# A change to a kernel

A Trainium2 kernel in raw Bass. Each change is traced through the code before it is run; then its result is given, and at the end why.

## The inputs

From the reference program:

~~~python
kernel_name = 'mk_recurrent_d2_jaxref_r4_1934f0'
~~~

The reference program's inputs, by name, type and shape:

~~~text
L0_attn_x: float32 [8, 512, 256]
L0_attn_w_qkv: float32 [768, 256]
L0_attn_w_out: float32 [256, 256]
L0_ffn_w_gate: int32 [768, 256]
L0_ffn_w_up: int32 [768, 256]
L0_ffn_w_down: int32 [256, 768]
L1_attn_in_proj_w: float32 [256, 768]
L1_attn_in_proj_b: float32 [768]
L1_attn_short_w: float32 [256, 1, 3]
L1_attn_short_b: float32 [256]
L1_attn_fw1: float32 [1, 64]
L1_attn_fb1: float32 [64]
L1_attn_fw2: float32 [64, 128]
L1_attn_fb2: float32 [128]
L1_attn_fw3: float32 [128, 512]
L1_attn_fb3: float32 [512]
L1_attn_out_w: float32 [256, 256]
L1_attn_out_b: float32 [256]
L1_ffn_wg1: float32 [256, 64]
L1_ffn_bg1: float32 [64]
L1_ffn_wg2: float32 [64, 40]
L1_ffn_bg2: float32 [40]
L1_ffn_We: float32 [20, 256, 256]
L1_ffn_be: float32 [20, 256]
~~~

## The kernel

This version passes the check below. Parts that the changes do not touch are left out, as marked.

~~~python
import math
import numpy as np
import concourse.bass as bass
from concourse import mybir
from contextlib import ExitStack
F32 = mybir.dt.float32
F32R = mybir.dt.float32r
F16 = mybir.dt.float16
I32 = mybir.dt.int32
U32 = mybir.dt.uint32
ALU = mybir.AluOpType
ACT = mybir.ActivationFunctionType
AX = mybir.AxisListType
P = 128
B, T, C = 8, 512, 256
NT = T // P
CC = C // P
NH, HD = 16, 16
NG, GH = 4, 4
# ... lines 20 to 25 left out
KH = 64
KP = 48
KM = 50
HG = 64
NE, TOPK = 20, 2
NBLK = B * T * TOPK // P + NE
FQ = 512
NQ = FQ // P
# ... lines 34 to 39 left out
def at_least(eng, sem, value):
    if isinstance(value, int) and value <= 0:
        return
    eng.wait_ge(sem, value)
def program(nc, x, wqkvT, woutT, wguT, wdT, wg1, bg1, wg2, bg2, winT, bin_, short, wo2, bo2, fw1, fb1, fw2, fb2,
# ... lines 45 to 52 left out
    with ctx:
# ... lines 54 to 64 left out
        def share(*tensors):
            made, off = [], cursor[0]
# ... lines 67 to 70 left out
        ident = keep("ident", [P, P])
# ... lines 72 to 96 left out
        Mparts = keep("Mparts", [P, 2, 2, 2, NT], F32R)
        mrow = keep("mrow", [2 * GH * NT, P])
# ... lines 99 to 129 left out
        PS = ctx.enter_context(nc.psum_tensor("PS", [P, 8, T], F32))
        def f(ap):
            return ap.bitcast(F32)
        w_in = sem("w_in"); w_ms = sem("w_ms"); w_hi = sem("w_hi"); w_done = sem("w_done")
        with nc.Block() as block:
            @block.sync
            def _(sp):
# ... lines 137 to 139 left out
                sp.dma_start(ident[:, :], ident_c).then_inc(w_in, 16)
# ... lines 141 to 147 left out
            def _(pool):
                made = 0
                def done(ins):
                    nonlocal made
                    made += 1
                    ins.then_inc(w_ms, 1)
                    pool.wait_ge(w_ms, made)
# ... lines 155 to 175 left out
            def _(dve):
                dve.memset(zeros[:, :], 0.0)
                dve.wait_ge(w_in, 16 * 9)
                for n, (w, src) in enumerate(((Wqkv, st_qkv), (Wout, st_out), (Wg1, st_g1))):
                    dve.wait_ge(w_hi, n + 1)
                    dve.tensor_tensor(w[:, LO, :, :], src[:, :, :], f(w[:, HI, :, :]), ALU.subtract)
                dve.tensor_copy(Wgu[:, :, :], st_gu[:, :, :]).then_inc(w_done, 1)
        names = """x_in ln_var ln_std ln_done tx xnT_hi xnT_lo qk_ps qk_hi qk_lo v_ps v_sb
            gu_ps silu_sb h32_sb h_hi h_lo h_lo_last down_ps g_sb ln2_var ln2_std ln2_done t2 xn2T_hi xn2T_lo hg_ps hg_sb
            lg_ps lg_in lge_sb x1_out xn2_out xn2T_out xres_in unit maxed m_parts mt mrow_sb m_in st_ps
            exped masked pv ot_sb otr rinv_sb on_sb ont ont_hi ont_lo op y_sb x1_sb step slots_clear"""
        S = {n: sem("s_" + n) for n in names.split()}
        UNITS = ((3, (0,), 512), (3, (1,), 512), (2, (0,), 384), (2, (1,), 384),
                 (1, (0, 1), 256), (0, (0, 1), 128))
        NU = len(UNITS)
        BANK = (0, 2, 4, 6, 4, 6)
# ... lines 192 to 205 stand in the diff
        S["stack_in"] = [sem(f"s_stack_in{g}") for g in range(NG)]
        S["spilt"] = [sem(f"s_spilt{m}") for m in range(2)]
        STACKED = 16 * 12
        def up_to(b):
            return min(b, B) if isinstance(b, int) else b
        with nc.Block() as block:
            @block.sync
            def _(sp):
# ... lines 214 to 216 left out
                def spill(b):
                    for g in range(NG):
                        at_least(sp, S["stack_in"][g], STACKED * b)
                    for m, (src, n) in enumerate(((qhl, 0), (khl, 1), (qhl, 0), (khl, 1))):
                        sp.wait_ge(S["qk_lo"], 4 * b + m + 1)
                        sp.dma_start(qk_parts[n, m // 2], f(src[:, m // 2, :, :])).then_inc(S["spilt"][m // 2], 16)
                def stack(b, g):
# ... lines 224 to 226 left out
                    for n, (dst, parts) in enumerate(((qs, Q_PARTS), (ks, K_PARTS))):
                        for blk, part in enumerate(parts):
                            for half in range(2):
                                src = qk_parts[n, g // 2, 64 * (g % 2):64 * (g % 2) + 64, part, :].rearrange(
                                    "(m h d) t -> h d m t", h=2, d=HD)
                                at = KH * half + HD * blk
# ... lines 233 to 247 left out
                def rows_of_maxima(b, g):
                    sp.wait_ge(S["mrow_sb"], NG * b + g + 1)
                    for half in range(2):
                        at = KH * half + KP
                        sp.dma_start(f(qs[at:at + 2, 2 * g:2 * g + 2, :]),
                                     mrow[16 * half:16 * half + 16, :]).then_inc(S["m_in"], 16)
# ... lines 254 to 287 left out
            def _(pe):
# ... lines 289 to 302 left out
                def project_qk(b, tiles):
                    for m in tiles:
# ... lines 305 to 308 left out
                        if m >= 2:
                            pe.wait_ge(S["qk_lo"], 4 * b + m - 1)
# ... lines 311 to 314 left out
                def project_v(b, tiles):
                    for t in tiles:
                        if t == 0:
                            at_least(pe, S["exped"], 48 * b)
                        if t == 2:
                            at_least(pe, S["ot_sb"], NG * b)
# ... lines 321 to 325 left out
                def gate_up(b, tiles, halves=range(2)):
                    for i in tiles:
                        bank = BANK[i]
                        gate_first = halves[0] == 0
# ... lines 330 to 336 stand in the diff
                            pe.wait_ge(S["xnT_lo"], b + 1)
                        elif i == 2:
                            at_least(pe, S["exped"], 48 * b)
                        elif i == 3:
                            pe.wait_ge(S["v_sb"], 2 * (b + 1))
                        elif i >= 4:
                            pe.wait_ge(S["h32_sb"], NF * b + i - 1)
                        for half in halves:
                            o = FF * half + P * i
                            last = split_products(PS[:, bank + half, :],
                                                  lambda i_, c: Wgu[:, c, o:o + P],
                                                  lambda j, c: xnT[:, j, c, :], pairs=((HI, HI), (HI, LO)))
                            last.then_inc(S["gu_ps"], 1)
                def down(b, first):
                    for t in range(NT):
                        if t == 2 and not first:
                            route_transposes(b - 1)
                        if t == 0:
                            at_least(pe, S["ont_lo"], b)
                            if isinstance(b, int) and b == 0:
                                pe.wait_ge(S["qk_lo"], 4)
                        for i in range(NF):
# ... lines 359 to 364 left out
                            for part in (HI, LO):
                                ins = pe.matmul(PS[:, t // 2, C * (t % 2):C * (t % 2) + C],
                                                 h[:, i, part, P * t:P * t + P], Wd[:, i, :],
                                                 start=(i == 0 and part == HI), stop=(i == NF - 1 and part == LO))
                        if t % 2:
                            ins.then_inc(S["down_ps"], 1)
                def route_transposes(b):
                    pe.wait_ge(S["ln2_done"], NT * (b + 1))
                    pe.wait_ge(S["y_sb"], 2 * (b + 1))
                    for c in range(CC):
                        for t in range(NT):
                            last = pe.transpose(PS[:, 2 + c, P * t:P * t + P], xn2[:, t, P * c:P * c + P],
                                                ident[:, :])
# ... lines 378 to 383 left out
                def route_logits(b):
                    pe.wait_ge(S["hg_sb"], b + 1)
# ... lines 386 to 389 left out
                def unit(b, g, u):
                    slot = slot_of(g, u)
                    if u == 0:
                        pe.wait_ge(S["stack_in"][g], STACKED * (b + 1))
                    if g == 0 and u == 0:
                        at_least(pe, S["xn2T_lo"], b)
# ... lines 396 to 409 stand in the diff
                    for n, pr in enumerate(pairs):
                        for half in range(2):
                            at = rows_of(half, KP)
                            pe.matmul(PS[:, slot + half, width * n:width * n + keys],
                                      qs[at, 2 * g + pr, P * qt:P * qt + P], ks[at, 2 * g + pr, 0:keys],
                                      start=n == 0, stop=False, skip_group_check=True)
                    for h_ in range(2):
                        for half in range(2):
                            at = rows_of(half, KH)
                            diagonal = PS[:, slot + half, :].rearrange("p (n k) -> p n k", n=len(pairs))[
                                :, :, keys - P + KH * h_:keys - P + KH * h_ + KH]
                            last = pe.matmul(diagonal, maskT[h_][at, :],
                                             eye64[at, :].unsqueeze(1).to_broadcast([KH, len(pairs), KH]),
# ... lines 423 to 432 stand in the diff
                        pe.wait_ge(S["xnT_lo"], up_to(b + 2))
                        pe.wait_ge(S["h32_sb"], NF * (b + 1))
                        at_least(pe, S["hg_sb"], b)
                    if step == 0:
                        pe.wait_ge(S["m_in"], 32 * (NG * b + g + 1))
                    for half in range(2):
                        fill = fill_of(pair, n, half)
                        if fill >= 3:
                            pe.wait_ge(S["exped"], 48 * b + fill - 2)
                        at = rows_of(half, KM)
                        for kt, col in FILLS[n]:
                            last = pe.matmul(PS[:, bank_of(fill), col:col + T - P * kt],
# ... lines 445 to 476 stand in the diff
                            pe.wait_ge(S["ot_sb"], NG * (b + 1))
                            pe.wait_ge(S["mrow_sb"], NG * (b + 1))
                            if not last:
                                pe.wait_ge(S["h32_sb"], NF * (b + 1) + 2)
                        for g in range(NG):
                            last = pe.transpose(PS[:, qt, P * g:P * g + P], OT[:, g, P * qt:P * qt + P], ident[:, :])
                        last.then_inc(S["otr"], 1)
                def output_transposes(b):
                    pe.wait_ge(S["on_sb"], NT * (b + 1))
                    for c in range(CC):
                        for t in range(NT):
                            last = pe.transpose(PS[:, c, P * t:P * t + P], On[:, t, P * c:P * c + P], ident[:, :])
# ... lines 489 to 539 left out
            def _(act):
# ... lines 541 to 552 left out
                def keep_v(b):
                    for n in range(2):
# ... lines 555 to 557 left out
                        act.activation(V[:, 2 * n:2 * n + 2, :, 0:HD].rearrange("p t h d -> p (t h) d"),
                                       PS[:, 6 + n, :].rearrange("p (x d) -> p x d", d=HD), ACT.Copy
                                       ).then_inc(S["v_sb"], 1)
                def silu_of_gate(b, i):
                    act.wait_ge(S["gu_ps"], 2 * NF * b + 2 * i + 1)
                    if i == 0:
                        at_least(act, S["pv"], NG * b - 1)
                    if i == FIRST_HALF:
                        at_least(act, S["pv"], NG * b)
                    if i >= 2:
                        act.wait_ge(S["h32_sb"], NF * b + i - 1)
                    act.activation(sil[:, i % 2, :], PS[:, BANK[i], :], ACT.Silu, scale=QSCALE
                                   ).then_inc(S["silu_sb"], 1)
# ... lines 571 to 575 left out
                def gate_of_output(b, first, last):
                    for n in range(2):
# ... lines 578 to 582 left out
                        act.activation(G[:, 2 * n:2 * n + 2, :].rearrange("p t e -> p (t e)"), PS[:, n, :],
                                       ACT.Silu, scale=QSCALE).then_inc(S["g_sb"], 1)
# ... lines 585 to 590 left out
                def route_hidden(b):
                    act.wait_ge(S["hg_ps"], b + 1)
                    act.activation(hgT[:, :], PS[:, 6, :], ACT.Gelu, bias=bg1c[:, 0:1]).then_inc(S["hg_sb"], 1)
                def route_exps(b):
                    act.wait_ge(S["lg_in"], b + 1)
                    act.activation(lge[:, :, :], lg[:, :, :], ACT.Exp).then_inc(S["lge_sb"], 1)
                def exps(b, g, step):
                    m, n = step // 3, step % 3
                    if step == 0 and g >= 2:
                        act.wait_ge(S["pv"], NG * b + g - 1)
                    if g == 0 and step == 0:
                        at_least(act, S["pv"], NG * b)
                        act.wait_ge(S["down_ps"], 2 * (b + 1))
                    for half in range(2):
                        fill = fill_of(2 * g + m, n, half)
                        width = WIDTH[n]
                        act.wait_ge(S["st_ps"], 48 * b + fill + 1)
                        act.activation(PT[:, g % 2, 2 * m + half, 512 * n:512 * n + width],
                                       PS[:, bank_of(fill), 0:width], ACT.Exp, scale=SCALE).then_inc(S["exped"], 1)
                def keep_heads(b, g):
                    act.wait_ge(S["pv"], NG * b + g + 1)
                    if g == 0:
                        for half in S["spilt"]:
                            act.wait_ge(half, 32 * up_to(b + 2))
                    act.activation(OT[:, g, :], PS[:, 7, :], ACT.Copy).then_inc(S["ot_sb"], 1)
                def attention(b, first, last):
# ... lines 617 to 630 stand in the diff
                    at_least(act, S["hg_ps"], b)
                    act.activation(OnT[:, HI, :, :], PS[:, 0:2, :], ACT.Copy).then_inc(S["ont_hi"], 1)
                def sequence(b, first=False, last=False):
                    for i in range(EARLY, NF):
                        silu_of_gate(b, i)
# ... lines 636 to 647 left out
                    if not last:
                        silu_of_gate(b + 1, 2)
# ... lines 650 to 664 left out
            def _(dve):
# ... lines 666 to 676 left out
                def norm_variance(b, norm):
# ... lines 678 to 684 left out
                    dve.tensor_scalar(ve[:, :], m_[:, :, 1], EPS, None, ALU.add).then_inc(S[var_sem], 1)
                def norm_rows(b, norm):
# ... lines 687 to 694 left out
                    for t in range(NT):
                        dve.tensor_scalar(dst[:, t, :], src[:, t, :], m_[:, t, 0:1], rs[:, t:t + 1],
                                          ALU.subtract, ALU.mult).then_inc(S[done_sem], 1)
# ... lines 698 to 705 left out
                def split_qk(b, tiles):
                    for m in tiles:
                        dve.wait_ge(S["qk_hi"], 4 * b + m + 1)
                        dst = khl if m % 2 else qhl
                        dve.tensor_tensor(dst[:, m // 2, LO, :], PS[:, m % 2, :], f(dst[:, m // 2, HI, :]),
                                          ALU.subtract).then_inc(S["qk_lo"], 1)
# ... lines 712 to 725 left out
                def route_step(b, n, ins, wait=True):
                    ins.then_inc(S["step"], 1)
                    if wait:
                        dve.wait_ge(S["step"], ROUTE_STEPS * b + n)
                def route_logits(b):
# ... lines 731 to 735 left out
                    dve.tensor_tensor(lg[:, :, :], lg[:, :, :],
                                      small[:, 0, :].unsqueeze(2).to_broadcast([P, NT, NE]),
                                      ALU.subtract).then_inc(S["lg_in"], 1)
# ... lines 739 to 754 left out
                def maxima(b, g, u):
                    slot = slot_of(g, u)
                    qt, pairs, keys = UNITS[u]
                    dve.wait_ge(S["unit"], NU * (NG * b + g) + u + 1)
                    if u == 0 and not (isinstance(b, int) and b == 0 and g == 0):
                        dve.wait_ge(S["m_parts"], NG * b + g)
                    both = PS[:, slot:slot + 2, :].rearrange("p h (n k) -> p h n k", n=len(pairs))[:, :, :, 0:keys]
# ... lines 762 to 765 left out
                    dve.tensor_reduce(out=out, in_=both, op=ALU.max, axis=AX.X, negate=True).then_inc(S["maxed"], 1)
                def parts_of_maxima(b, g):
                    dve.wait_ge(S["maxed"], NU * (NG * b + g + 1))
                    at_least(dve, S["mt"], NG * b + g)
                    dve.tensor_copy(Mparts[:, :, HI, :, :], Mneg[:, :, :, :]).then_inc(S["mhi"], 1)
                    dve.wait_ge(S["mhi"], NG * b + g + 1)
# ... lines 772 to 781 stand in the diff
                    qk_tiles = iter(range(4))
                    for u in range(2, NU + 1):
                        if not last and u != 4:
                            split_qk(b + 1, (next(qk_tiles),))
                        if u < NU:
                            maxima(b, 0, u)
                        if u == NU - 1:
# ... lines 789 to 792 left out
                def attention(b, first):
                    for g in range(1, NG):
                        for u in range(NU):
# ... lines 796 to 800 left out
                def normed_heads(b):
                    for qt in range(NT):
                        dve.wait_ge(S["otr"], NT * b + qt + 1)
                        if qt == 0:
                            for half in S["spilt"]:
                                dve.wait_ge(half, 32 * up_to(b + 2))
# ... lines 807 to 816 left out
                def residual(b):
                    for n in range(2):
                        dve.wait_ge(S["op"], 2 * b + n + 1)
                        dve.wait_ge(S["g_sb"], 2 * b + n + 1)
                        part = G[:, 2 * n:2 * n + 2, :].rearrange("p t e -> p (t e)")
                        dve.tensor_tensor(part, PS[:, 2 + n, :], part, ALU.mult).then_inc(S["y_sb"], 1)
                    dve.wait_ge(S["y_sb"], 2 * (b + 1))
                    dve.wait_ge(S["xres_in"], 16 * (b + 1))
                    dve.tensor_tensor(xres[:, :, :], xres[:, :, :], G[:, :, :], ALU.add).then_inc(S["x1_sb"], 1)
# ... lines 826 to 872 left out
            def _(pool):
# ... lines 874 to 880 left out
                def masks(b):
                    for g in range(NG):
                        for j in range(GH):
                            pool.wait_ge(S["exped"], 48 * b + fill_of(2 * g + j // 2, 2, j % 2) + 1)
# ... lines 885 to 892 left out
                            last.then_inc(S["masked"], 1)
# ... lines 894 to 915 left out
        idle_q = keep("idle_q", [P, 4])
        ramp_col = ident[:, 0:1]
# ... lines 918 to 923 left out
        HA = keep("HA", [P, 2, 2, C])
        HB = keep("HB", [P, 2, 2, C])
        HN = keep("HN", [P, 2, 2, C])
# ... lines 927 to 935 left out
        Vf = keep("Vf", [P, 2, NQ, C])
        tmp = keep("tmp", [P, 4, 2 * C])
        tmq = keep("tmq", [P, 4, 2 * C])
        Z = keep("Z", [P, 2, NQ, C])
# ... lines 940 to 966 left out
        def over_s2(name, shape, dt=F32):
            nonlocal off
# ... lines 969 to 972 left out
        before = over_s2("before", [P, P])
# ... lines 974 to 977 left out
        NTT = B * NT
        onehot = [over_s2(f"onehot{k}", [P, NTT, NE]) for k in range(TOPK)]
        cnt = over_s2("cnt", [P, NTT, NE])
        tots = [over_s2(f"tots{k}", [P, NTT, NE]) for k in range(3)]
        slot = over_s2("slot", [P, NTT, NE])
        slotf = over_s2("slotf", [P, NTT, TOPK])
# ... lines 984 to 990 stand in the diff
        def transform(pe, src, bank, done):
            for half in range(2):
                for q_ in range(NQ):
                    n = 0
# ... lines 995 to 1000 left out
                    if q_ % 2:
                        last.then_inc(done, 1)
        with nc.Block() as block:
# ... lines 1004 to 1029 left out
            def _(act):
# ... lines 1031 to 1039 left out
                act.activation(v2[:, HI, :, :], Z[:, 0, :, :], ACT.Copy).then_inc(f_hi, 1)
# ... lines 1041 to 1071 left out
            def _(dve):
                made = [0]
                def step(ins):
                    made[0] += 1
                    ins.then_inc(r_dve, 1)
                    dve.wait_ge(r_dve, made[0])
# ... lines 1078 to 1086 left out
                tiles = lambda n: PS[:, n:n + 2, 0:16 * NE].rearrange("p a (t e) -> p a t e", e=NE)
# ... lines 1088 to 1109 left out
                step(dve.tensor_tensor(slot[:, :, :], slot[:, :, :], bc_e(per[:, 5, :], NTT), ALU.add))
                step(dve.tensor_tensor(halves(slot), halves(slot), tiles(0), ALU.add))
                for k in range(TOPK):
                    step(dve.tensor_tensor(onehot[k][:, :, :], onehot[k][:, :, :], slot[:, :, :], ALU.mult))
                    step(dve.tensor_reduce(out=slotf[:, :, k], in_=onehot[k][:, :, :], op=ALU.add, axis=AX.X))
# ... lines 1115 to 1117 left out
                step(dve.tensor_reduce(out=slotcnt[:, :],
                                       in_=be_cmp[:, :, :], op=ALU.add, axis=AX.X))
                step(dve.tensor_scalar(block_expert[:, :], slotcnt[:, :], float(NE - 1), None, ALU.min))
                dve.wait_ge(f_ps, 3)
                for n in range(2):
                    last = dve.tensor_tensor(Z[:, 0, 2 * n:2 * n + 2, :], PS[:, 6 + n, :].rearrange("p (t c) -> p t c", t=2),
                                             fb3b[:, :].unsqueeze(1).to_broadcast([P, 2, C]), ALU.add)
                last.then_inc(f_cf, 1)
                dve.wait_ge(t_hi, 1)
                dve.tensor_tensor(Fwd[:, LO, :, :], st_f[:, :, :], f(Fwd[:, HI, :, :]), ALU.subtract)
                dve.wait_ge(f_hi, 1)
                dve.tensor_tensor(v2[:, LO, :, :], Z[:, 0, :, :], f(v2[:, HI, :, :]), ALU.subtract).then_inc(f_lo, 1)
# ... lines 1130 to 1136 stand in the diff
            before()
            turn(0)
            with eng.Fori(1, B - 1) as b:
                turn(b)
            turn(B - 1, last=True)
        with nc.Block() as block:
            @block.sync
            def _(sp):
                def load_T(b):
# ... lines 1146 to 1157 stand in the diff
                            load_experts(sp, n)
                turns(sp, lambda: None, turn)
            @block.tensor
            def _(pe):
                def products(out, lhs, rhs, chunks, stop=True):
                    n, last = len(PAIRS) * chunks, None
                    for c in range(chunks):
                        for i, j in PAIRS:
                            n -= 1
                            last = pe.matmul(out, lhs(i, c), rhs(j, c), start=last is None, stop=stop and n == 0,
                                             skip_group_check=not stop)
                    return last
                def project(b):
                    pe.wait_ge(U["xT_in"], 16 * (b + 1))
                    at_least(pe, U["vf_sb"], 4 * b)
# ... lines 1173 to 1188 left out
                def back_whole(b):
                    pe.wait_ge(U["z_lo"], 2 * b + 1)
# ... lines 1191 to 1194 left out
                def back_mixed(b):
                    pe.wait_ge(U["z_lo"], 2 * (b + 1))
                    for m in range(CC):
                        n = 0
                        for c in range(NQ):
                            for i, j in PAIRS:
                                n += 1
                                last = pe.matmul(PS[:, 6 + m, T // 2:T], Zs[:, i, 1, c, P * m:P * m + P],
                                                 Inv[:, j, c, 0:T // 2], start=False, stop=n == 3 * NQ,
                                                 skip_group_check=True)
                        last.then_inc(U["y_ps"], 1)
                def project_out(b, last):
                    pe.wait_ge(U["o_lo"], b + 1)
                    pe.wait_ge(U["v2_lo"], B if last else b + 2)
                    if last:
                        pe.wait_ge(U["s_sb"], 2 * b)
                    for t in range(NT):
                        ins = products(PS[:, 4 + t // 2, C * (t % 2):C * (t % 2) + C],
                                       lambda i, c: oTs[:, i, c, P * t:P * t + P], lambda j, c: Wo2[:, j, c, :], CC)
                        if t % 2:
                            ins.then_inc(U["s_ps"], 1)
# ... lines 1216 to 1231 left out
            def _(act):
# ... lines 1233 to 1249 left out
                    act.activation(v2[:, HI, :, :].rearrange("p (a t) c -> p a (t c)", a=2), PS[:, 4:6, :], ACT.Copy
                                   ).then_inc(U["v2_hi"], 1)
                def transformed(b):
                    for n in range(4):
# ... lines 1254 to 1260 stand in the diff
                    if z == 0:
# ... lines 1262 to 1269 stand in the diff
                    at_least(act, U["s_ps"], 2 * b)
                    act.activation(oTs[:, HI, :, :], o32[:, :, :], ACT.Copy).then_inc(U["o_hi"], 1)
                def before():
                    projected(0, (0, 1))
# ... lines 1274 to 1277 left out
                def turn(b, last=False):
                    split_z(b, 0)
# ... lines 1280 to 1283 left out
                    split_z(b, 1)
# ... lines 1285 to 1292 left out
            def _(dve):
# ... lines 1294 to 1307 left out
                def split_v(b):
                    dve.wait_ge(U["v2_hi"], b + 1)
                    dve.tensor_tensor(v2[:, LO, :, :].rearrange("p (a t) c -> p a (t c)", a=2), PS[:, 4:6, :],
                                      f(v2[:, HI, :, :]).rearrange("p (a t) c -> p a (t c)", a=2), ALU.subtract
                                      ).then_inc(U["v2_lo"], 1)
                def split_z(b, z):
                    dve.wait_ge(U["z_hi"], 2 * b + z + 1)
                    dve.tensor_tensor(Zs[:, LO, z, :, :], Z[:, z, :, :], f(Zs[:, HI, z, :, :]), ALU.subtract
                                      ).then_inc(U["z_lo"], 1)
                def with_filter(b):
                    made = 0
                    def step(ins):
                        nonlocal made
                        made += 1
                        ins.then_inc(U["dstep"], 1)
                    def done(n):
                        dve.wait_ge(U["dstep"], ND * b + n)
                    flat = lambda ap: ap.rearrange("p q c -> p (q c)")
# ... lines 1326 to 1356 stand in the diff
                    dve.tensor_copy(posb[:, :, :], pos[:, bass.ds(b, 1), :, :].rearrange("p o t k -> p (o t) k")
                                    ).then_inc(U["posb_sb"], 1)
                def gated(b):
                    for m in range(CC):
                        dve.wait_ge(U["y_ps"], 2 * b + m + 1)
                        if m == 0:
                            at_least(dve, U["o_lo"], b)
                            dve.wait_ge(U["vx_sb"], 4 * (b + 1))
                        dve.tensor_tensor(o32[:, m, :], PS[:, 6 + m, :], x2_of(b, m), ALU.mult).then_inc(U["o_sb"], 1)
                def split_o(b):
                    dve.wait_ge(U["o_hi"], b + 1)
                    dve.tensor_tensor(oTs[:, LO, :, :], o32[:, :, :], f(oTs[:, HI, :, :]), ALU.subtract
                                      ).then_inc(U["o_lo"], 1)
                def branch_out(b):
                    for n in range(2):
                        dve.wait_ge(U["s_ps"], 2 * b + n + 1)
                        if n == 0:
                            dve.wait_ge(U["o_sb"], 2 * (b + 1))
                        dve.tensor_tensor(s2[:, bass.ds(NT * b + 2 * n, 2), :],
                                          PS[:, 4 + n, :].rearrange("p (t c) -> p t c", t=2),
                                          bo2b[:, :].unsqueeze(1).to_broadcast([P, 2, C]), ALU.add
                                          ).then_inc(U["s_sb"], 1)
# ... lines 1379 to 1381 left out
                def turn(b, last=False):
                    with_filter(b)
# ... lines 1384 to 1388 left out
                    split_z(b, 1)
                    if not last:
                        split_v(b + 1)
                    gated(b)
                    split_o(b)
                turns(dve, before, turn)
# ... lines 1395 to 1432 stand in the diff
        cursor[0] = after_shared
        Wes = keep("Wes", [P, 2, CC, NE * C], F32R)
        RING, HALF = 6, 3
        xb = keep("xb", [P, RING, C])
# ... lines 1437 to 1466 left out
        W = {n: sem("e_" + n + "_of") for n in "tr hi lo out kept".split()}
# ... lines 1468 to 1473 left out
        with nc.Block() as block:
# ... lines 1475 to 1488 left out
            def _(pe):
# ... lines 1490 to 1497 left out
                def turn(i, last=False):
                    for u in range(RING):
# ... lines 1500 to 1505 left out
                        for c in range(CC):
                            for a, z in PAIRS:
                                ins = pe.matmul(PS[:, HALF + u % HALF, 0:C], xbT[:, u, a, c, :],
                                                Wes[:, z, c, bass.ds(expert * C, C)], start=n == 0, stop=n == 5)
                                n += 1
                        ins.then_inc(W["out"], 1)
# ... lines 1512 to 1525 left out
            def _(dve):
                def split(i, u):
                    dve.wait_ge(W["hi"], RING * i + u + 1)
                    r = u % RING
                    dve.tensor_tensor(xbT[:, r, LO, :, :].rearrange("p c k -> p (c k)"), PS[:, u % HALF, 0:C],
                                      f(xbT[:, r, HI, :, :]).rearrange("p c k -> p (c k)"), ALU.subtract
                                      ).then_inc(W["lo"], 1)
                def turn(i, last=False):
                    for u in range(RING):
# ... lines 1535 to 1540 left out
                        dve.tensor_tensor(yb[:, u, :], PS[:, HALF + u % HALF, 0:C], bes[:, bass.ds(expert * C, C)],
                                          ALU.add).then_inc(W["kept"], 1)
# ... lines 1543 to 1553 left out
        X = {n: sem("x_" + n) for n in "idle posc_sb acc_sb acc2_sb sg_sb prod out_sb".split()}
# ... lines 1555 to 1560 left out
        with nc.Block() as block:
# ... lines 1562 to 1571 left out
            def _(pool):
                def pair(i):
                    for e in range(2):
# ... lines 1575 to 1578 left out
                        pool.tensor_tensor(idle_q[:, 3:4], ramp_col[:, :], ramp_col[:, :], ALU.mult
                                           ).then_inc(X["idle"], 1)
# ... lines 1581 to 1683 left out
~~~

## The check

Each version is built for the chip and then run in the instruction-level simulator with its race detector on. The run must end, and the outputs must be finite and agree with the reference within bounds. A version can fail by a data race, a semaphore race, a deadlock, NaN or inf, wrong values, a read of memory that it has not written, or a refusal by the build. The simulator fills memory that was never written with NaN and refuses most reads of bytes that still belong to an earlier tile. The race detector takes semaphore waits and drains, with what follows from them, as order. Queue order serves between TensorE's matmuls and transposes, except in the row-tile case below; on another engine it does not order a compute instruction's write after an earlier compute instruction's read, whatever the distance. It also counts as data races, when nothing orders them, two engines on one PSUM bank and 32-partition quadrant, reads included; two matmuls from different row tiles of one tiling mode into one bank and quadrant; and two Pool instructions in which different Q7 cores both read or both write the same 16 partitions, the cores being counted from each operand's start partition. A wait on an engine's compute instruction covers its earlier compute instructions. Most reads of SBUF or PSUM bytes last written under another tensor's name are refused, padding included.

## Change 1, to the kernel above

~~~diff
--- before.py
+++ after.py
@@ -192,14 +192,18 @@
         FILLS = (((0, 0),), ((1, 0), (3, 384)), ((2, 0),))
         WIDTH = (512, 512, 256)
         COL = {0: 0, 1: 512, 2: 1024, 3: 896}
+        MT_BANK, MT_COL = 6, 384
         def slot_of(g, u):
-            if g == 0:
-                return 2 if u % 2 == 0 else 4
-            return 2 * (((NU + 1) * g + u + 1) % 2)
+            if u % 2 == 0:
+                return 2
+            return 4 if g == 0 else 0
         def rows_of(half, n):
             return slice(KH * half, KH * half + n)
         def fill_of(pair, n, half):
             return 6 * pair + 2 * n + half
+        LAG = 2
+        def fill_at(s, k):
+            return (s - 1, k - LAG) if k >= LAG else (s - 2, k - LAG + NU)
         def bank_of(fill):
             return 4 + fill % 3
         S["mhi"] = sem("s_mhi")
@@ -330,7 +334,7 @@
                         if not gate_first:
                             assert i < 2
                         elif i == 0:
-                            at_least(pe, S["mrow_sb"], NG * b)
+                            at_least(pe, S["maxed"], NU * NG * b)
                             if isinstance(b, int) and b == 0:
                                 pe.wait_ge(S["qk_lo"], 4)
                             pe.wait_ge(S["xnT_hi"], b + 1)
@@ -396,14 +400,10 @@
                     elif g == 0 and u == 1:
                         pe.wait_ge(S["xnT_lo"], up_to(b + 2))
                         pe.wait_ge(S["h32_sb"], NF * (b + 1))
-                    elif g == 1 and u == 0:
-                        pe.wait_ge(S["qk_lo"], 4 * up_to(b + 2))
-                        pe.wait_ge(S["g_sb"], 2 * (b + 1))
-                    elif u == 0:
-                        pe.wait_ge(S["maxed"], NU * (NG * b + g))
-                    elif u == 1:
-                        pe.wait_ge(S["mrow_sb"], NG * b + g)
                     else:
+                        if g == 1 and u == 1:
+                            pe.wait_ge(S["qk_lo"], 4 * up_to(b + 2))
+                            pe.wait_ge(S["g_sb"], 2 * (b + 1))
                         pe.wait_ge(S["maxed"], NU * (NG * b + g) + u - 1)
                     qt, pairs, keys = UNITS[u]
                     width = 512 // len(pairs)
@@ -423,10 +423,15 @@
                                              start=False, stop=h_ == 1, skip_group_check=True)
                     last.then_inc(S["unit"], 1)
                 def maxima_as_rows(b, g):
-                    slot = slot_of(g, NU)
                     pe.wait_ge(S["m_parts"], NG * b + g + 1)
-                    pe.matmul(PS[0:2 * GH * NT, slot, 0:P], f(Mparts[:, :, :, :, :]).rearrange("p h r m t -> p (h r m t)"),
-                              ident[:, :], start=True, stop=True).then_inc(S["mt"], 1)
+                    if g == 0:
+                        at_least(pe, S["hg_sb"], b)
+                        at_least(pe, S["v_sb"], 2 * (b + 1))
+                    else:
+                        pe.wait_ge(S["exped"], 48 * b + fill_of(2 * g - 1, 1, 0) + 1)
+                    pe.matmul(PS[0:2 * GH * NT, MT_BANK, MT_COL:MT_COL + P],
+                              f(Mparts[:, :, :, :, :]).rearrange("p h r m t -> p (h r m t)"),
+                              ident[:, :], start=True, stop=True, skip_group_check=True).then_inc(S["mt"], 1)
                 def transposed_scores(b, g, step):
                     pair, n = 2 * g + step // 3, step % 3
                     if pair == 0 and n == 0:
@@ -445,32 +450,37 @@
                                              ks[at, pair, P * kt:P * kt + P], qs[at, pair, P * kt:T],
                                              start=True, stop=True)
                         last.then_inc(S["st_ps"], 1)
-                def values(b, g):
-                    at_least(pe, S["ot_sb"], NG * b + g)
-                    if g == 0:
-                        at_least(pe, S["lg_in"], b)
-                    pe.wait_ge(S["exped"], 48 * b + 12 * (g + 1))
-                    pe.wait_ge(S["masked"], 16 * b + 4 * (g + 1))
-                    for kt in range(NT):
+                def values(b, g, tiles):
+                    if tiles[0] == 0:
+                        at_least(pe, S["ot_sb"], NG * b + g)
+                        if g == 0:
+                            at_least(pe, S["lg_in"], b)
+                        pe.wait_ge(S["exped"], 48 * b + 12 * (g + 1))
+                        pe.wait_ge(S["masked"], 16 * b + 4 * (g + 1))
+                    for kt in tiles:
                         for j in range(GH):
                             last = pe.matmul(PS[32 * j:32 * j + 32, 7, P * kt:T], V[:, kt, GH * g + j, :],
                                              PT[:, g % 2, j, COL[kt]:COL[kt] + T - P * kt],
-                                             start=kt == 0, stop=kt == NT - 1)
-                    last.then_inc(S["pv"], 1)
+                                             start=kt == 0, stop=kt == NT - 1, skip_group_check=True)
+                    if tiles[-1] == NT - 1:
+                        last.then_inc(S["pv"], 1)
                 def attention(b, last):
                     for s in range(1, NG + 2):
-                        for u in range(NU + 1):
-                            if s < NG and u < NU:
-                                unit(b, s, u)
-                            if u == 1 and 2 <= s:
-                                values(b, s - 2)
-                            if s == NG and u in (1, 2, 4, 6) and not last:
-                                n = (1, 2, 4, 6).index(u)
-                                gate_up(b + 1, (n // 2,), (n % 2,))
-                            if s <= NG and u > 0:
-                                transposed_scores(b, s - 1, u - 1)
-                        if s < NG:
-                            maxima_as_rows(b, s)
+                        for k in range(NU):
+                            if s < NG and k != 1:
+                                unit(b, s, k)
+                            if k == 1 and s <= NG:
+                                if s > 1:
+                                    maxima_as_rows(b, s - 1)
+                                if s < NG:
+                                    unit(b, s, k)
+                            g, step = fill_at(s, k)
+                            if 0 <= g < NG:
+                                transposed_scores(b, g, step)
+                            if s == NG and k < 4 and not last:
+                                gate_up(b + 1, (k // 2,), (k % 2,))
+                            if s >= 2 and k >= 3:
+                                values(b, s - 2, ((0,), (1,), (2, 3))[k - 3])
                 def heads_as_rows(b, last):
                     for qt in range(NT):
                         if qt == 0:
@@ -617,14 +627,16 @@
                     if not first:
                         route_exps(b - 1)
                     for s in range(1, NG + 2):
-                        if s == NG + 1 and not last:
-                            silu_of_gate(b + 1, 0)
-                            silu_of_gate(b + 1, 1)
-                        for step in range(6):
-                            if s <= NG:
-                                exps(b, s - 1, step)
-                            if step == 2 and s >= 2:
-                                keep_heads(b, s - 2)
+                        for k in range(NU):
+                            g, step = fill_at(s, k)
+                            if 0 <= g < NG:
+                                exps(b, g, step)
+                            if k == 1 and s >= 3:
+                                keep_heads(b, s - 3)
+                    if not last:
+                        silu_of_gate(b + 1, 0)
+                        silu_of_gate(b + 1, 1)
+                    keep_heads(b, NG - 1)
                 def split_output(b):
                     act.wait_ge(S["ont"], b + 1)
                     at_least(act, S["xn2T_out"], 16 * b)
@@ -772,10 +784,9 @@
                     dve.tensor_tensor(Mparts[:, :, LO, :, :], Mneg[:, :, :, :], f(Mparts[:, :, HI, :, :]), ALU.subtract
                                       ).then_inc(S["m_parts"], 1)
                 def rows_of_maxima(b, g):
-                    slot = slot_of(g, NU)
                     dve.wait_ge(S["mt"], NG * b + g + 1)
                     at_least(dve, S["m_in"], 32 * (NG * b + g))
-                    dve.tensor_copy(mrow[:, :], PS[0:2 * GH * NT, slot, 0:P]).then_inc(S["mrow_sb"], 1)
+                    dve.tensor_copy(mrow[:, :], PS[0:2 * GH * NT, MT_BANK, MT_COL:MT_COL + P]).then_inc(S["mrow_sb"], 1)
                 def first_group(b, first, last):
                     maxima(b, 0, 0)
                     maxima(b, 0, 1)
@@ -984,7 +995,7 @@
         be_cmp = over_s2("be_cmp", [P, NBLK, NE])
         assert off <= after_shared
         U = {n: sem("u_" + n) for n in """xT_in xr_in posb_sb sent vx_ps vx_sb conv0 conv tr v2_hi v2_lo vf_ps vf_sb
-            dstep pstep z_hi z_lo y_ps o_sb o_hi o_lo s_ps s_sb""".split()}
+            dstep idle z_hi z_lo y_ps o_sb o_hi o_lo s_ps s_sb""".split()}
         r_in = sem("r_in"); r_pool = sem("r_pool"); r_dve = sem("r_dve"); r_ps = sem("r_ps")
         t_hi = sem("t_hi"); t_in = sem("t_in"); f_ps = sem("f_ps"); f_sb = sem("f_sb")
         f_hi = sem("f_hi"); f_lo = sem("f_lo"); h_sb = sem("h_sb"); f_cf = sem("f_cf")
@@ -1130,7 +1141,7 @@
                 dve.wait_ge(h_sb, 6)
                 step(dve.tensor_copy(HN[0:1, :, 0, :], HB[0:1, :, 0, :]))
                 dve.memset(HB[0:1, :, 0, :], 0.0)
-        ND, NPQ = 13, 7
+        ND = 20
         def x2_of(b, m):
             return s2[:, bass.ds(NT * b + 2 * m, 2), :].rearrange("p t c -> p (t c)")
         def turns(eng, before, turn):
@@ -1146,12 +1157,12 @@
                     at_least(sp, U["vx_ps"], 4 * b)
                     sp.dma_start(f(xT[:, :, :, :]), xn2T_parts[b]).then_inc(U["xT_in"], 16)
                 def turn(b, last=False):
+                    if not last:
+                        load_T(b + 1)
                     if not (isinstance(b, int) and b == 0):
                         sp.wait_ge(U["sent"], 128 * b)
                         sp.dma_start(xrows[:, :, :], xn2_rows[b].rearrange("(t p) d -> p t d", p=P)
                                      ).then_inc(U["xr_in"], 16)
-                    if not last:
-                        load_T(b + 1)
                     if isinstance(b, int) and b == 0:
                         sp.dma_start(bes[:, :], be.partition_broadcast(P)).then_inc(b_in, 16)
                         for n in range(WE_RING):
@@ -1254,7 +1265,6 @@
                         act.wait_ge(U["vf_ps"], 4 * b + n + 1)
                         if n == 0:
                             at_least(act, U["dstep"], ND * b)
-                            at_least(act, U["pstep"], NPQ * b)
                         act.activation(Vf[:, n // 2, 2 * (n % 2):2 * (n % 2) + 2, :].rearrange("p q c -> p (q c)"),
                                        PS[:, n, :], ACT.Copy).then_inc(U["vf_sb"], 1)
                 def split_z(b, z):
@@ -1262,8 +1272,7 @@
                         act.wait_ge(U["dstep"], ND * b + 6)
                         at_least(act, U["y_ps"], 2 * b)
                     else:
-                        act.wait_ge(U["dstep"], ND * b + ND)
-                        act.wait_ge(U["pstep"], NPQ * (b + 1))
+                        act.wait_ge(U["dstep"], ND * (b + 1))
                     act.activation(Zs[:, HI, z, :, :], Z[:, z, :, :], ACT.Copy).then_inc(U["z_hi"], 1)
                 def split_o(b):
                     act.wait_ge(U["o_sb"], 2 * (b + 1))
@@ -1326,31 +1335,41 @@
                     re = lambda h_: flat(Vf[:, h_, 0:2, :])
                     im = lambda h_: flat(Vf[:, h_, 2:4, :])
                     tb = lambda t_, h_: flat(t_[:, h_, :, :])
-                    mul = lambda n, a_, b_: step(dve.tensor_tensor(tmp[:, n, :], a_, b_, ALU.mult))
+                    def mul(at, a_, b_):
+                        step(dve.tensor_tensor(at, a_, b_, ALU.mult))
+                    t = [tmp[:, n, :] for n in range(4)]
+                    q = [tmq[:, n, :] for n in range(4)]
                     dve.wait_ge(U["vf_sb"], 4 * b + 2)
                     at_least(dve, U["z_lo"], 2 * b)
-                    mul(0, re(0), tb(HA, 0))
-                    mul(1, im(0), tb(HB, 0))
-                    mul(2, re(0), tb(HB, 0))
-                    mul(3, im(0), tb(HN, 0))
+                    mul(t[0], re(0), tb(HA, 0))
+                    mul(t[1], im(0), tb(HB, 0))
+                    mul(t[2], re(0), tb(HB, 0))
+                    mul(t[3], im(0), tb(HN, 0))
                     done(2)
-                    step(dve.tensor_tensor(flat(Z[:, 0, 0:2, :]), tmp[:, 0, :], tmp[:, 1, :], ALU.subtract))
+                    step(dve.tensor_tensor(flat(Z[:, 0, 0:2, :]), t[0], t[1], ALU.subtract))
                     done(4)
-                    step(dve.tensor_tensor(flat(Z[:, 0, 2:4, :]), tmp[:, 2, :], tmp[:, 3, :], ALU.add))
-                    done(5)
-                    mul(0, re(0), tb(HA, 1))
-                    mul(1, im(0), tb(HB, 1))
+                    step(dve.tensor_tensor(flat(Z[:, 0, 2:4, :]), t[2], t[3], ALU.add))
+                    mul(q[0], re(0), tb(HA, 1))
+                    mul(q[1], im(0), tb(HB, 1))
+                    mul(q[2], re(0), tb(HB, 1))
+                    split_z(b, 0)
+                    mul(q[3], im(0), tb(HN, 1))
                     dve.wait_ge(U["vf_sb"], 4 * b + 4)
                     done(6)
-                    mul(2, re(1), tb(HA, 0))
-                    mul(3, im(1), tb(HB, 0))
-                    split_z(b, 0)
-                    done(8)
-                    step(dve.tensor_tensor(tmp[:, 0, :], tmp[:, 0, :], tmp[:, 1, :], ALU.subtract))
+                    mul(t[0], re(1), tb(HA, 0))
+                    mul(t[1], im(1), tb(HB, 0))
+                    mul(t[2], re(1), tb(HB, 0))
+                    mul(t[3], im(1), tb(HN, 0))
                     done(10)
-                    step(dve.tensor_tensor(tmp[:, 2, :], tmp[:, 2, :], tmp[:, 3, :], ALU.subtract))
-                    done(12)
-                    step(dve.tensor_tensor(flat(Z[:, 1, 0:2, :]), tmp[:, 0, :], tmp[:, 2, :], ALU.add))
+                    step(dve.tensor_tensor(q[0], q[0], q[1], ALU.subtract))
+                    step(dve.tensor_tensor(q[2], q[2], q[3], ALU.add))
+                    done(14)
+                    step(dve.tensor_tensor(t[0], t[0], t[1], ALU.subtract))
+                    step(dve.tensor_tensor(t[2], t[2], t[3], ALU.add))
+                    done(17)
+                    step(dve.tensor_tensor(flat(Z[:, 1, 0:2, :]), q[0], t[0], ALU.add))
+                    done(18)
+                    step(dve.tensor_tensor(flat(Z[:, 1, 2:4, :]), q[2], t[2], ALU.add))
                     assert made == ND
                 def slots_of(b):
                     at_least(dve, U["sent"], 128 * b)
@@ -1395,38 +1414,17 @@
                 branch_out(B - 1)
             @block.gpsimd
             def _(pool):
-                flat = lambda ap: ap.rearrange("p q c -> p (q c)")
-                def with_filter(b):
-                    made = 0
-                    def step(ins):
-                        nonlocal made
-                        made += 1
-                        ins.then_inc(U["pstep"], 1)
-                    pool.wait_ge(U["vf_sb"], 4 * b + 2)
-                    at_least(pool, U["z_lo"], 2 * b)
-                    mul = lambda n, a_, b_: step(pool.tensor_tensor(tmq[:, n, :], flat(a_), flat(b_), ALU.mult))
-                    mul(0, Vf[:, 0, 0:2, :], HB[:, 1, :, :])
-                    mul(1, Vf[:, 0, 2:4, :], HN[:, 1, :, :])
-                    pool.wait_ge(U["vf_sb"], 4 * b + 4)
-                    mul(2, Vf[:, 1, 0:2, :], HB[:, 0, :, :])
-                    mul(3, Vf[:, 1, 2:4, :], HN[:, 0, :, :])
-                    pool.wait_ge(U["pstep"], NPQ * b + 2)
-                    step(pool.tensor_tensor(tmq[:, 0, :], tmq[:, 0, :], tmq[:, 1, :], ALU.add))
-                    pool.wait_ge(U["pstep"], NPQ * b + 4)
-                    step(pool.tensor_tensor(tmq[:, 2, :], tmq[:, 2, :], tmq[:, 3, :], ALU.add))
-                    pool.wait_ge(U["pstep"], NPQ * b + 6)
-                    step(pool.tensor_tensor(flat(Z[:, 1, 2:4, :]), tmq[:, 0, :], tmq[:, 2, :], ALU.add))
                 def send(b):
                     pool.wait_ge(U["xr_in"], 16 * (b + 1))
                     pool.wait_ge(U["posb_sb"], b + 1)
-                    pool.wait_ge(U["pstep"], NPQ * (b + 1))
-                    pool.tensor_tensor(idle_q[:, 2:3], ramp_col[:, :], ramp_col[:, :], ALU.mult)
+                    at_least(pool, U["idle"], b)
+                    pool.tensor_tensor(idle_q[:, 2:3], ramp_col[:, :], ramp_col[:, :], ALU.mult
+                                       ).then_inc(U["idle"], 1)
                     for t in range(NT):
                         for k in range(TOPK):
                             pool.indirect_dma_start(slots_in, bass.IndirectOffsetOnAxis(posb[:, t, k:k + 1], axis=0),
                                                     xrows[:, t, :], None).then_inc(U["sent"], 16)
                 def turn(b, last=False):
-                    with_filter(b)
                     send(b)
                 turns(pool, lambda: None, turn)
                 pool.wait_ge(U["sent"], 128 * B)
~~~

### Trace

1. The hunks in order.
   - `slot_of`: even units go to banks 2,3; odd units go to 4,5 for g=0 and to 0,1 otherwise. New constants `MT_BANK, MT_COL = 6, 384`. `LAG` and `fill_at` delay the score fills by two steps.
   - `gate_up`: the `mrow_sb` wait for i=0 becomes `maxed` at NU*NG*b.
   - `unit`: the per-case waits are replaced by `maxed` at NU*(NG*b+g)+u-1, with `qk_lo` and `g_sb` at g=1,u=1.
   - `maxima_as_rows`: the output moves to bank 6, columns 384..511, with waits on `hg_sb`/`v_sb` or `exped`.
   - `values` takes `tiles`; the PE `attention` order changes.
   - ACT `attention`: exps are lagged and `keep_heads` moves.
   - DVE `rows_of_maxima` reads bank 6.
   - Semaphore `pstep` becomes `idle`; ND becomes 20; the sync loads are reordered.
   - The DVE `with_filter` takes over Pool's `tmq` work; Pool keeps `send`.

2. Unit slots. unit(1,0) writes banks 2,3 after `maxed` >= 6*(4b+1)-1, so maxima(0,4), the last slot-2 reader, is done. unit(1,1) writes banks 0,1 after `qk_lo` 4*up_to(b+2) and `g_sb` 2(b+1), so ACT's reads of banks 0,1 are done. unit(2,1) waits for `maxed` 6*(4b+2), meaning maxima(1,5) is done, and that was the last reader of banks 0,1. unit(g,u) for u>=2 waits for maxima(g,u-2), which used the same slot. The slots are sound.

3. Fill order. `fill_at(1,2)` is (0,0), `fill_at(1,5)` is (0,3), `fill_at(2,0)` is (0,4), `fill_at(2,1)` is (0,5), `fill_at(5,1)` is (3,5), and `fill_at(5,2)` is (4,0), which is skipped. Each group gets steps 0..5 once, and ACT walks the same function. `fill - 2` on `exped` is the count after fill-3, the last user of the same bank, so fill against fill holds.

4. Could the new `exped` wait deadlock? For s=2, g=1, `maxima_as_rows` waits for 48b + fill_of(1,1,0) + 1 = 48b+9. Fill 8 belongs to (0, step 4), issued at s=2, k=0, before k=1. ACT reaches it without needing later PE work, since masks and `pv` for group 0 are not needed there. No cycle shows.

5. Bank 6 for g=0. The transpose waits on `m_parts`, `hg_sb` and `v_sb`, which together cover ACT's reads of bank 6. The next bank 6 fill is fill 2, after scores(0, step 0), which waits for `m_in` 32*(4b+1). That DMA waits for `mrow_sb`, so DVE's read is finished. That case is ordered.

6. Bank 6 for g=1: does anything hold the next fill until DVE has read the transposed maxima? At s=2, k=1 the PE order is `maxima_as_rows(b, 1)`, then `unit(b, 2, 1)`, then `transposed_scores(b, 0, 5)`. The transpose output is [32, 128] at bank 6, columns 384..511, partitions 0..31, raising `mt`. DVE then does `dve.wait_ge(S["mt"], NG * b + g + 1)` and `tensor_copy(mrow, PS[0:32, MT_BANK, ...])`, reading bank 6, quadrant 0.
   Step 5 gives pair 1, n=2: fills 10 and 11. `bank_of(11)` = 4 + 11%3 = 6. FILLS[2] writes columns 0..255 on all 128 partitions, quadrant 0 included. Columns are disjoint from 384..511, but the Trainium skill's PSUM page says the collision is by bank and 32-partition quadrant, not by address.

7. The waits between `mt` and fill 11 on PE. unit(2,1): `maxed` 6*(4b+2), raised by maxima(1,5) before m_parts(1), hence before the copy. Its other branches need g=0, g=1 or u=0. transposed_scores(0,5): `pair == 0 and n == 0` is false, `step == 0` is false; fill 10 waits for `exped` 48b+8, fill 11 for 48b+9. The transpose already waited for 48b+9. ACT's exps wait on `st_ps`, `pv` and, at g=0, step 0, `down_ps`, none of which depends on `mrow_sb`(1).
   The first PE waits that imply the copy come at k=2, after fill 11: `m_in` 32*(4b+2) at scores(1, step 0) is one of them. Wherever the left-out DVE lines 796 to 800 call `rows_of_maxima`, its read comes after `mt`, so it cannot precede the PE waits above by any edge. The PE write of fill 11 and the DVE read are unordered in bank 6, quadrant 0.

8. The same pair meets a second party: ACT's exps for fill 11 read bank 6, all partitions, after `st_ps`, with no order against DVE's copy. g=2 (fill 23, s=3) and g=3 (fill 35, s=4) repeat it; at s=4 there is not even a unit between the transpose and the fill.

9. The split of `values`: tile 0 carries the waits and the last tile raises `pv`; k=3,4,5 cover kt 0, 1 and 2,3. `keep_heads(s-3)` at k=1 waits for `pv` raised at s-1. exps(g>=2, step 0) at s=g+1 need `pv` of g-2, issued at s=g. No cycle.

10. `gate_up(b+1, 0)` writes banks 0,1 and, for i=1, banks 2,3 after all 24 maxima of turn b; only bank 6 holds the transposed rows, so dropping `mrow_sb` there leaves banks 0..3 covered.

11. `with_filter` counts: t muls 1..4, Z halves 5,6, q muls 7..10, t muls 11..14, q combines 15,16, t combines 17,18, Z writes 19,20 = ND. done(6) precedes reuse of t; done(10) covers q[3]; done(14) covers t; done(17) covers q[0] and t[0]; done(18) covers t[2]. `split_z(b, 0)` waits for `z_hi`, which needs `dstep` 6, already issued: no deadlock. vf reads of half 1 follow the wait for 4b+4. `Z[:, 1]` reuse follows `z_lo` 2b.

12. Pool's `idle` wait for b orders each dummy write after the previous one. The removed `pstep` waits have their replacement in `dstep` ND*(b+1) on ACT, as Vf, tmq and Z are now DVE's. `load_T` first merely changes queue order; xrows still waits for `sent`.

13. Ranking: the bank 6 conflict of steps 6 to 8 has no ordering edge on any schedule and arises from the first turn. Numbers would likely be right by address, and no hang or build refusal was found. The forecast is a data race reported in the PSUM bank that the transposed maxima share with the score fills.

Verdict before the run: it fails with a data race (chance of passing: 9 in 100).

### Result

The version failed with a data race.

~~~text
PsumBankConflict: PSUM bank conflict (core 0): DVE READ(PS) and the earlier PE WRITE(PS) both use PSUM bank 6, partitions 0-31, and nothing orders them: the earlier instruction is PE instruction #294 and engine DVE is only synchronized with PE instructions through #286.
Prior Instruction I-882 :  PE Matmult wait:S[s_exped]>=9 out=[dt.float32@PS_set+3072:[[4096, 128], [1, 256]]] in=[dt.float32r@qs_70_set+262912:[[4096, 50], [1, 256]], dt.float32r@ks_71_set+262912:[[4096, 50], [1, 128]]] start_tensor_calc=True stop_tensor_calc=True tile_size=(64, 128) tile_position=(64, 0)  update:S[s_st_ps]++1
Current Instruction I-3526 : DVE TensorCopy wait:S[s_m_in]>=32 out=[dt.float32@mrow_76_set:[[128, 32], [1, 128]]] in=[dt.float32@PS_set+3456:[[4096, 32], [1, 128]]]  update:S[s_mrow_sb]++1
~~~

## Trying a fix

Steps 6 and 7 found this: PE #294, writing PS+3072, is fill 11; DVE I-3526, reading PS+3456, is `rows_of_maxima(0, 1)`. Both use bank 6, partitions 0-31. Fills 11, 23 and 35 each need the preceding transpose's `mrow_sb` count first; fill 47 has no new transpose.

~~~diff
--- before.py
+++ after.py
@@ -445,4 +445,6 @@
                         if fill >= 3:
                             pe.wait_ge(S["exped"], 48 * b + fill - 2)
+                        if step == 5 and half == 1 and g < NG - 1:
+                            pe.wait_ge(S["mrow_sb"], NG * b + g + 2)
                         at = rows_of(half, KM)
                         for kt, col in FILLS[n]:
~~~

For g = 0, 1, 2 the wait asks for 4b+2, 4b+3, 4b+4, so DVE's copy ends before the next bank 6 fill, and ACT follows through `st_ps`. The new risk is a deadlock, but `m_in` at the following k already demands the same copy, and the unit of k=1 is issued first. The left-out DVE lines likely copy before maxima(b, g, 1). A second hidden race elsewhere remains the larger doubt. Chance of passing: 82 in 100.

The patched version passed the check.

The pass confirms that the wait before fills 11, 23 and 35 orders the pair and ends without deadlock; the patched version was not run on a chip. It cures the fault and keeps every hunk, giving up the overlap of those fills, and of what PE issues between them and the next `m_in` wait, with DVE's copy. The forecast's "the unit of k=1 is issued first" fails for fill 35: at s=4 no unit is issued. "The left-out DVE lines likely copy before maxima(b, g, 1)" leans on lines not printed. No other place needs mending on the printed lines.

## Why change 1 failed

The Trainium skill's PSUM page sets the rule by bank and 32-partition quadrant, and measures this pairing on trn2 as `PSUM_COLLISION` with mostly wrong reads, even at disjoint columns. On hardware the same error is to be expected whenever the accesses overlap (not run). Before the change the transpose used the unit slots, banks 0 or 2, and `unit` waited for `mrow_sb` at u==1.

The trace in hindsight. Steps 6 and 7 decided the verdict: the fill and the copy share bank 6, and the `exped` count that fill 11 asks for was already awaited by the transpose.

Step 8's repeats recount correctly: fills 23 and 35 both give 4+2, bank 6. Its second pair, ACT's exps reading against DVE's copy, was not reported. The patched version orders it too, since ACT waits for `st_ps` of a fill that now follows the copy.

Step 5 rests on the left-out call of `maxima_as_rows(b, 0)`, and step 7 on the left-out DVE lines. Step 7's "wherever" is too wide: a copy placed after `maxima(b, 2, 2)` would follow `unit(b, 2, 2)`, which PE issues after fill 11, so that pair would be ordered. The kernel before the change rules this placement out: there `unit(b, 2, 1)` waited for `mrow_sb` of g=1, and `maxima(b, 2, 1)` waits for that unit, so the copy must come before it. The patched version's pass supports the closures of steps 9 to 12, whose lines it leaves as they were.

To carry over. When a small PSUM result moves into spare columns of a bank that other matmuls rotate through, list the other accesses to that bank and quadrant, reads included. For each one on another engine than the small result's write or its read, find what orders the two, in either direction; one wait may order several.
